# A change to a kernel

A Trainium2 kernel in Tile for eight cores. Each change is traced through the code before it is run; then its result is given, and at the end why.

## The inputs

From the reference program:

~~~python
kernel_name = 'mk_adj_resnorm_d2_adj_r2_ae2b60'
_drawn_inputs = setup_float32
def setup_float32(seed: int=0):
    np.random.seed(seed)
    _w = jnp.asarray
    def _rec_inputs():
        import jax
        import jax.numpy as jnp
        _gk = jax.random.key(0)
        x = -0.000929 + 1 * jax.random.normal(jax.random.fold_in(_gk, 1), (4096, 128), jnp.float32)
        _a = jax.random.bernoulli(jax.random.fold_in(_gk, 2), 0.00390625, (4096, 4096))
        _a = jnp.logical_or(_a, jnp.eye(4096, dtype=bool))
        _af = _a.astype(jnp.float32)
        _af = _af * jax.random.uniform(jax.random.fold_in(_gk, 3), (4096, 4096), jnp.float32, 0.05, 1)
        adj = _af
        return (x, adj)
    x, adj = _rec_inputs()
    def _L0_gnn_setup():
        import jax, jax.numpy as jnp
        import numpy as np
        N = 4096
        H = 128
        key = jax.random.key(0)
        k_x, k_A, k_W = jax.random.split(key, 3)
        x = jax.random.normal(k_x, (N, H), dtype=jnp.float32)
        A = jax.random.uniform(k_A, (N, N), dtype=jnp.float32)
        alpha = jnp.array([0.5], dtype=jnp.float32)
        bound = 1.0 / np.sqrt(H)
        W = jax.random.uniform(k_W, (H, H), dtype=jnp.float32, minval=-bound, maxval=bound)
        b = jnp.zeros((H,), dtype=jnp.float32)
        t = jnp.zeros((1,), dtype=jnp.float32)
        return {'t': t, 'x': x, 'A': A, 'alpha': alpha, 'W': W, 'b': b}
    _L0_gnn_all = _L0_gnn_setup()
    _L0_gnn_in = {k: v for k, v in _L0_gnn_all.items() if k in ('t', 'alpha', 'W', 'b')}
    del _L0_gnn_all
    def _L1_gnn_setup():
        import jax, jax.numpy as jnp
        import numpy as np
        K = 5
        TAU = 0.5
        N = 4096
        IN_DIM = 128
        OUT_DIM = 128
        def _cheb_coeff(k_order: int, tau: float) -> jnp.ndarray:
            ks = jnp.arange(k_order, dtype=jnp.float32)
            x_k = jnp.cos(jnp.pi * (ks + 0.5) / k_order)
            return 2.0 / k_order * jnp.exp(-tau * x_k)
        key = jax.random.key(0)
        k1, k2, k3 = jax.random.split(key, 3)
        x = jax.random.normal(k1, (N, IN_DIM), dtype=jnp.float32)
        laplacian = jax.random.normal(k2, (N, N), dtype=jnp.float32) / np.sqrt(N)
        limit = np.sqrt(6.0 / (IN_DIM + OUT_DIM))
        theta = jax.random.uniform(k3, (K, IN_DIM, OUT_DIM), dtype=jnp.float32, minval=-limit, maxval=limit)
        return {'x': x, 'laplacian': laplacian, 'theta': theta}
    _L1_gnn_all = _L1_gnn_setup()
    _L1_gnn_in = {k: v for k, v in _L1_gnn_all.items() if k in ('theta',)}
    del _L1_gnn_all
    return {'x': x, 'adj': adj, 'L0_gnn_t': _L0_gnn_in['t'], 'L0_gnn_alpha': _L0_gnn_in['alpha'], 'L0_gnn_W': _L0_gnn_in['W'], 'L0_gnn_b': _L0_gnn_in['b'], 'L1_gnn_theta': _L1_gnn_in['theta']}
def setup_float32(seed=0):
    import zlib
    import numpy as np
    out = dict(_drawn_inputs(seed))
    spreads = {'L0_gnn_b': (0.0, 0.1)}
    factors = {}
    for name, (base, spread) in spreads.items():
        noise = np.random.default_rng([zlib.crc32(name.encode()), seed]).standard_normal(out[name].shape)
        drawn = base * np.exp(spread * noise) if base else spread * noise
        out[name] = jnp.asarray(drawn.astype(out[name].dtype))
    for name, factor in factors.items():
        out[name] = (out[name] * factor).astype(out[name].dtype)
    return out
def setup_inputs():
    return {k: jnp.asarray(v).astype(jnp.bfloat16) for k, v in setup_float32(0).items()}
~~~

## The kernel

This version passes the check below.

~~~python
import math
from concourse import bass
from concourse import mybir
NC = 8
P = 128
D = 128
N = 4096
RPC = N // NC
IB = RPC // P
NCH = N // P
K = 5
TAU = 0.5
EPS = 1e-5
BF = mybir.dt.bfloat16
F32 = mybir.dt.float32
ALU = mybir.AluOpType
ACT = mybir.ActivationFunctionType
ENG = mybir.EngineType
def input_shard_spec():
    rows = (("core_a", "core_b", "hbm"), None)
    return {"adj": rows}
NB = 4
CB = NCH // NB
LOADS = "A00 A01 X0 A02 A03 X1 X2 X3 a W t4 b A10 A11 A12 A13 A20 A21 A22 A23 A30 A31 A32 A33 th".split()
COST = {"W": 182, "a": 56, "A": 794, "X": 794, "b": 182, "t4": 182, "th": 728}
def plan(loads=LOADS, first=9866, own_at=19300):
    arrive, t, idx = {}, first, {}
    for n, l in enumerate(loads):
        c = COST.get(l) or COST[l[0]]
        t += c
        if t > own_at and "own" not in arrive:
            t += 728
            arrive["own"] = t + 1300
        arrive[l] = t + 1270
        idx[l] = n
    steps = {}
    def add(name, eng, dur, deps, prio, alloc=False, frees=None, at=0):
        engs = dur if isinstance(dur, dict) else {eng: dur}
        steps[name] = dict(engs=engs, deps=deps, prio=prio, alloc=alloc, frees=frees, at=at)
    PE_V, V_PE, VV = 190, 170, 130
    add(("small",), "v", 140, [], -50, at=arrive["a"])
    add(("xd",), "p", 2800, [(("V", 0, 0), 0)], -30)
    add(("xT",), "t", 264, [], 3, alloc=True, at=arrive["own"])
    add(("xTc",), "s", 620, [(("xT",), PE_V), (("small",), VV)], 3, frees=("xT",))
    add(("W",), "t", 66, [], idx["W"], alloc=True, at=arrive["W"])
    add(("Wc",), "s", 158, [(("W",), PE_V)], -60, frees=("W",))
    add(("thp",), "t", 66, [], 6, alloc=True, at=arrive["t4"])
    add(("th4",), "v", 190, [(("thp",), PE_V)], -10, frees=("thp",))
    add(("xm",), "v", 550, [(("xd",), 0)], 4, at=arrive["own"])
    add(("xs",), "p", 100, [(("xm",), 150)], -10)
    for i in range(IB):
        add(("xn", i), "p", 492, [(("xs",), 100)], -10)
    for k in range(K - 1):
        add(("th", k), "v", 100, [], 50 - k, at=arrive["th"])
    for i in range(IB):
        for t_ in range(IB):
            n = idx[f"A{i}{t_}"]
            at = arrive[f"A{i}{t_}"]
            add(("V", i, t_), "v", 602, [], n, at=at)
            add(("rs", i, t_), "s", 950, [], n, at=at)
            for b in range(NB):
                deps = [(("V", i, t_), V_PE)]
                if i == 3:
                    deps.append((("ab", 0), V_PE))
                if b or t_:
                    deps.append((("m", i, t_, b - 1) if b else ("m", i, t_ - 1, NB - 1), 0))
                add(("m", i, t_, b), "t", 200, deps, 20 * i + t_, at=arrive[f"X{b}"])
        last = ("m", i, IB - 1, NB - 1)
        c = -100 + i
        add(("deg", i), "t", 260, [(("rs", i, t_), V_PE) for t_ in range(IB)], c, alloc=True)
        add(("ab", i), "v", 263, [(("m", i, t_, NB - 1), PE_V) for t_ in range(IB)] + [(("xTc",), 200), (("small",), VV)], c)
        add(("dg", i), "v", 90, [(("deg", i), PE_V), (("small",), VV)], c, frees=("deg", i))
        add(("i1", i), "v", 70, [(("dg", i), VV)], c + 5)
        add(("i2", i), "v", 75, [(("i1", i), VV)], c + 5)
        add(("i3", i), "v", 70, [(("i2", i), VV)], c + 5)
        add(("w", i), "t", 66, [(("ab", i), V_PE), (("Wc",), V_PE)], c, alloc=True)
        add(("u", i), "v", 263, [(("w", i), PE_V), (("i3", i), VV)], c, frees=("w", i))
        add(("z", i), "v", 202, [(("u", i), VV), (("xn", i), VV)], c)
        add(("zt", i), "t", 66, [(("z", i), V_PE)], c, alloc=True)
        add(("zc", i), "s", 158, [(("zt", i), PE_V)], c, frees=("zt", i))
        add(("e4", i), "t", 66, [(("zc", i), V_PE), (("th4",), V_PE)], c, alloc=True)
        add(("bs", i), "v", 202, [(("z", i), VV)], c)
        add(("ba", i), "v", 75, [(("bs", i), VV)], c)
        add(("sq", i), "s", 188, [(("ba", i), VV)], c)
        add(("rc", i), "v", 75, [(("sq", i), VV)], c)
        add(("ec", i), "s", 260, [(("e4", i), PE_V), (("rc", i), VV)], c, frees=("e4", i))
        add(("ap", i), "v", 256, [(("rc", i), VV)], c + 20)
        add(("x1", i), "t", 66, [(("ap", i), V_PE)], c, alloc=True)
        add(("xc", i), "s", 158, [(("x1", i), PE_V)], c + 20, frees=("x1", i))
        add(("send", 0, i), "p", 150, [(("ec", i), 100)], c)
    pre = [(0, 0), (1, 0), (0, 1), (1, 1), (0, 2), (1, 2), (2, 0), (2, 1)]
    post = [(0, 3), (1, 3), (2, 2), (2, 3), (3, 0), (3, 1), (3, 2), (3, 3)]
    for s in range(4):
        if s == 3:
            pre, post = pre[:6], post[:2] + pre[6:] + post[2:]
        for i in range(IB):
            dep = [(("fin", s - 2, i), V_PE)] if s > 1 else [(("xc", k), V_PE) for k in range(IB)] if s else []
            if s == 0 and i:
                dep = [(("ab", i), V_PE)]
            add(("base", s, i), "t", 66, dep + [(("xc", i), V_PE)] + [(("th", 3 - s), V_PE)], 1000 + 100 * s + 10 + i / 10)
            for g in range(IB):
                o = (pre + post).index((i, g))
                if s == 0:
                    o = g * 3 + i if i < 3 else 12 + g
                o += 10 if o >= 8 else 0
                d = [(("send", s, g), 2250)] + ([(("V", i, t_), V_PE) for t_ in range(IB)] if s == 0 else [])
                for hf in range(2):
                    add(("unit", s, i, g, hf), "t", 264, dep + d, 1000 + 100 * s + o)
            parts = [(("unit", s, i, g, hf), PE_V) for g in range(IB) for hf in range(2)] + [(("base", s, i), PE_V)]
            c = -200 + i
            if s < 3:
                add(("fin", s, i), "v", 263, parts, c)
                add(("send", s + 1, i), "p", 150, [(("fin", s, i), 100)], c)
            else:
                if i < 2:
                    add(("pf", i), "p", 900, [(("fin", 1, i), VV), (("ap", i), VV)], 100 + i, at=0)
                    add(("fin", 3, i), "v", 202, parts + [(("pf", i), VV)], c)
                    add(("fbs", i), "v", 202, [(("fin", 3, i), VV)], c)
                else:
                    add(("res", i), "t", 132, dep + [(("fin", 1, i), V_PE), (("xc", i), V_PE)], 1310)
                    add(("fbs", i), "v", 220, parts + [(("res", i), PE_V)], c)
                add(("fba", i), "v", 75, [(("fbs", i), VV)], c)
                add(("fsq", i), "s", 188, [(("fba", i), VV)], c)
                add(("frc", i), "v", 75, [(("fsq", i), VV)], c)
                add(("fap", i), "v", 256, [(("frc", i), VV)], c)
                add(("fsend", i), "p", 150, [(("fap", i), 100)], c)
    free = {"t": 11900, "v": 9500, "s": 12000, "p": 9500}
    ended, order = {}, []
    banks = {f"tp{k}": 0 for k in range(4)} | {"acc3": 0}
    holds = {}
    todo = dict(steps)
    rank = {n: j for j, n in enumerate(steps)}
    while todo:
        best = None
        for name, st in todo.items():
            if any(d not in ended for d, _ in st["deps"]):
                continue
            ready = max([st["at"]] + [ended[d] + l for d, l in st["deps"]])
            bank = None
            if st["alloc"]:
                avail = [(t, k) for k, t in banks.items() if t is not None]
                if not avail:
                    continue
                t, bank = min(avail)
                ready = max(ready, t)
            elif "acc3" in banks and name[:3] in (("unit", 0, 0), ("base", 0, 0)):
                if banks["acc3"] is None:
                    continue
                ready = max(ready, banks["acc3"])
            for e, dur in st["engs"].items():
                begin = max(ready, free[e])
                if e == "t":
                    dur = dur * 1.62 if begin < 13400 else dur * 0.81 if begin < 17000 else dur
                key = (begin, st["prio"], begin + dur, rank[name])
                if best is None or key < best[0]:
                    best = (key, name, e, begin, dur, bank)
        _, name, e, begin, dur, bank = best
        ended[name] = free[e] = begin + dur
        st = todo.pop(name)
        if bank:
            banks[bank], holds[name] = None, bank
        elif name[:3] in (("unit", 0, 0), ("base", 0, 0)):
            banks.pop("acc3", None)
        if st["frees"]:
            banks[holds[st["frees"]]] = begin + dur + 150
        order.append((begin, name, e, bank))
    order.sort(key=lambda o: o[0])
    return order, ended
def _coeffs():
    return [2.0 / K * math.exp(-TAU * math.cos(math.pi * (k + 0.5) / K)) for k in range(K)]
def kernel(tc, ins, outs):
    nc = tc.nc
    x, adj = ins["x"], ins["adj"]
    W, bvec, alpha, theta = ins["L0_gnn_W"], ins["L0_gnn_b"], ins["L0_gnn_alpha"], ins["L1_gnn_theta"]
    out = outs[0]
    ck = _coeffs()
    LCH = 16
    with (
        tc.sbuf_pool(name="big", bufs=1) as big,
        tc.sbuf_pool(name="sm", bufs=1) as sm,
        tc.sbuf_pool(name="wk", bufs=4) as wk,
        tc.psum_pool(name="aps", bufs=1) as aps,
        tc.manual_schedule(engines={ENG.PE, ENG.DVE, ENG.Activation, ENG.Pool}),
    ):
        A = [[big.tile([P, 1024], BF, name=f"A{i}_{t}") for t in range(IB)] for i in range(IB)]
        AT = [big.tile([P, NCH // 2, P, 2], BF, name=f"AT{i}") for i in range(IB)]
        XS = [big.tile([P, CB, D], BF, name=f"XS{n}") for n in range(NB)]
        junk = [big.tile([P, 1024], BF, name=f"junk{k}") for k in range(2)]
        rows = sm.tile([P, IB, IB], F32, name="rows")
        spread = sm.tile([P, P + 3], F32, name="spread")
        x_sb = sm.tile([P, IB, D], BF, name="x_sb")
        w_sb = sm.tile([P, D], BF, name="w_sb")
        b_sb = sm.tile([P, D], BF, name="b_sb")
        a_sb = sm.tile([P, 1], BF, name="a_sb")
        th4_sb = sm.tile([P, D], BF, name="th4_sb")
        th_sb = sm.tile([P, K - 1, D], BF, name="th_sb")
        adj_v = adj[:, :].rearrange("(n i t) (a c) -> i t a n c", n=32, i=IB, a=4)
        x_v = x[:, :].rearrange("(p k) d -> p k d", k=NCH)
        ident = sm.tile([P, P], BF, name="ident")
        warm = sm.tile([P, P], BF, name="warm")
        eps_t = sm.tile([P, 1], F32, name="eps_t")
        sq = sm.tile([P, 1], F32, name="sq")
        nc.vector.memset(warm[:], 0.0)
        nc.gpsimd.memset(ident[:], 0.0)
        nc.gpsimd.affine_select(
            out=ident[:], in_=ident[:], compare_op=ALU.not_equal, fill=1.0, base=0, pattern=[[-1, P]], channel_multiplier=1
        )
        nc.vector.memset(eps_t[:], EPS)
        nc.scalar.activation(out=sq[:], in_=eps_t[:], func=ACT.Sqrt, bias=eps_t[:, 0:1])
        pid = nc.gpsimd.partition_id()
        for l in LOADS:
            if l[0] == "A":
                i, t = int(l[1]), int(l[2])
                nc.sync.dma_start(out=A[i][t][:], in_=adj_v[i, t])
            elif l[0] == "X":
                n = int(l[1])
                nc.sync.dma_start(out=XS[n][:], in_=x_v[:, n * CB : (n + 1) * CB, :])
            elif l == "b":
                nc.sync.dma_start(out=b_sb[:], in_=bvec[:].partition_broadcast(P))
            elif l == "W":
                nc.sync.dma_start(out=w_sb[:], in_=W[:, :])
            elif l == "a":
                nc.sync.dma_start(out=a_sb[:], in_=alpha[:].partition_broadcast(P))
            elif l == "t4":
                nc.sync.dma_start(out=th4_sb[:], in_=theta[K - 1, :, :])
            else:
                nc.sync.dma_start(out=th_sb[:], in_=theta[: K - 1, :, :].rearrange("k d o -> d k o"))
        wps = aps.tile([P, 512], F32, name="tp0", tag="tp0")
        def filler(n):
            for _ in range(n):
                nc.tensor.matmul(out=wps[:, :P], lhsT=warm[:], rhs=warm[:], start=True, stop=True)
        nhalf = sm.tile([P, P], BF, name="nhalf")
        nc.vector.tensor_scalar(out=nhalf[:], in0=ident[:], scalar1=-0.5, scalar2=None, op0=ALU.mult)
        cen = sm.tile([P, P], BF, name="cen")
        nc.vector.tensor_scalar(out=cen[:], in0=ident[:], scalar1=-1.0 / D, scalar2=None, op0=ALU.add)
        xm_t = sm.tile([P, IB], F32, name="xm_t")
        xcen = sm.tile([P, IB, D], F32, name="xcen")
        nc.gpsimd.memset(spread[:], 0.0)
        for a in range(4):
            nc.gpsimd.affine_select(
                out=spread[:], in_=spread[:], compare_op=ALU.not_equal, fill=1.0, base=3 - P * a, pattern=[[-1, P + 3]], channel_multiplier=4
            )
        filler(26)
        a_f = sm.tile([P, 1], F32, name="a_f")
        oma = sm.tile([P, 1], F32, name="oma")
        xoT = sm.tile([P, IB, P], BF, name="xoT")
        eall = [big.tile([P, IB, CB, D], BF, name=f"eall{s}") for s in range(4)]
        yall = [big.tile([P, CB, D], BF, name=f"yall{i}") for i in range(IB)]
        ths = sm.tile([P, K, D], BF, name="ths")
        wT = sm.tile([P, D], BF, name="wT")
        x1b = sm.tile([P, IB, D], BF, name="x1b")
        x1T = sm.tile([P, RPC], BF, name="x1T")
        e = [sm.tile([P, IB, D], BF, name=f"e{s}") for s in range(4)]
        yb = sm.tile([P, IB, D], BF, name="yb")
        out_v = out[:, :].rearrange("(p k i t) d -> i p k (t d)", p=P, k=2, i=IB)
        with tc.collective(
            replica_groups=[list(range(NC))],
            shared_outs=[t[:] for t in yall + eall],
            sems=16 + 4,
        ) as cc:
            sem = cc.sems
            acc = {}
            tmp = {}
            bank = None
            def ps_bf():
                return aps.tile([P, 1024], BF, name=bank, tag=bank)
            def ps_f():
                return aps.tile([P, 512], F32, name=bank, tag=bank)
            def work(name, cols, dt=F32):
                return wk.tile([P, cols], dt, name=name, tag=name)
            def small(e):
                nc.vector.tensor_copy(out=a_f[:], in_=a_sb[:])
                nc.vector.tensor_scalar(out=oma[:], in0=a_sb[:], scalar1=-1.0, scalar2=1.0, op0=ALU.mult, op1=ALU.add)
            def xT(e):
                tmp["xT"] = ps_bf()
                for i in range(IB):
                    nc.tensor.transpose(out=tmp["xT"][:, i * P : (i + 1) * P], in_=x_sb[:, i, :], identity=ident[:])
            def xTc(e):
                nc.scalar.activation(
                    out=xoT[:].rearrange("p i m -> p (i m)"), in_=tmp["xT"][:, : IB * P], func=ACT.Copy, scale=oma[:, 0:1]
                )
            def rs(e, i, t):
                nc.scalar.activation(out=junk[t % 2][:], in_=A[i][t][:], func=ACT.Identity, accum_out=rows[:, i, t : t + 1])
            def deg(e, i):
                tmp["deg", i] = ps_f()
                for t in range(IB):
                    nc.tensor.matmul(
                        out=tmp["deg", i][:, :1], lhsT=spread[:, 3 - t : 3 - t + P], rhs=rows[:, i, t : t + 1], start=t == 0, stop=t == IB - 1
                    )
            def V(e, i, t):
                dst = AT[i][:].bitcast(F32).rearrange("p k (n t) u -> p k n (t u)", t=IB)[:, :, :, t]
                src = A[i][t][:].bitcast(F32).rearrange("p (n k) -> p k n", k=NCH // 2)
                tmp["V", i, t] = nc.vector.transpose(out=dst, in_=src)
            def xd(e):
                own_v = x[bass.ds(pid * RPC, RPC), :].rearrange("(n i t) d -> i n t d", n=32, i=IB)
                for i in range(IB):
                    ld = nc.gpsimd.dma_start(out=x_sb[:, i, :], in_=own_v[i])
                    if i == 0:
                        tc.add_manual_dep(
                            ld.ins, tmp["V", 0, 0].ins.name, mybir.DependencyInfo(mybir.DependencyClass.Sync, mybir.DependencyReason.DATA),
                            reason="order of the DMA queues",
                        )
            def chunk(i, k):
                return AT[i][:, k // 2, :, k % 2]
            def W_(e):
                tmp["W"] = ps_bf()
                nc.tensor.transpose(out=tmp["W"][:, :P], in_=w_sb[:], identity=ident[:])
            def Wc(e):
                nc.scalar.copy(out=wT[:], in_=tmp["W"][:, :P])
            def thp(e):
                tmp["thp"] = ps_f()
                nc.tensor.matmul(out=tmp["thp"][:, :D], lhsT=cen[:], rhs=th4_sb[:], start=True, stop=True)
            def xm(e):
                nc.vector.tensor_reduce(out=xm_t[:], in_=x_sb[:], axis=mybir.AxisListType.X, op=ALU.add)
            def xs(e):
                nc.gpsimd.tensor_scalar(out=xm_t[:], in0=xm_t[:], scalar1=-1.0 / D, scalar2=None, op0=ALU.mult)
            def xn(e, i):
                nc.gpsimd.tensor_scalar(out=xcen[:, i, :], in0=x_sb[:, i, :], scalar1=xm_t[:, i : i + 1], scalar2=None, op0=ALU.add)
            def th4(e):
                nc.vector.tensor_scalar(out=ths[:, 4, :], in0=tmp["thp"][:, :D], scalar1=2.0 * ck[4], scalar2=None, op0=ALU.mult)
            def th(e, k):
                nc.vector.tensor_scalar(out=ths[:, k, :], in0=th_sb[:, k, :], scalar1=ck[k], scalar2=None, op0=ALU.mult)
            def m(e, i, t, b):
                if t == 0 and b == 0:
                    acc[i] = aps.tile([P, 512], F32, name=f"acc{i % 3}", tag=f"acc{i % 3}")
                o = acc[i][:, :P].rearrange("p (n t) -> p n t", t=IB)[:, :, t]
                for k in range(CB):
                    nc.tensor.matmul(
                        out=o, lhsT=XS[b][:, k, :], rhs=chunk(i, b * CB + k)[:, t::IB],
                        start=(b == 0 and k == 0), stop=(b == NB - 1 and k == CB - 1),
                    )
            def ab(e, i):
                tmp["ab", i] = work("ab", D, BF)
                nc.vector.scalar_tensor_tensor(
                    out=tmp["ab", i][:], in0=acc[i][:, :D], scalar=a_f[:, 0:1], in1=xoT[:, i, :], op0=ALU.mult, op1=ALU.add
                )
            def dg(e, i):
                tmp["dg", i], tmp["inv", i] = work("dg", 1), work("inv", 1)
                nc.vector.tensor_scalar(
                    out=tmp["dg", i][:], in0=tmp["deg", i][:, :1], scalar1=a_f[:, 0:1], scalar2=oma[:, 0:1], op0=ALU.mult, op1=ALU.add
                )
            def i1(e, i):
                d_ = tmp["dg", i][:]
                nc.vector.scalar_tensor_tensor(out=tmp["inv", i][:], in0=d_, scalar=0.0, in1=d_, op0=ALU.is_equal, op1=ALU.add)
            def i2(e, i):
                nc.vector.reciprocal(out=tmp["inv", i][:], in_=tmp["inv", i][:])
            def i3(e, i):
                v_ = tmp["inv", i][:]
                nc.vector.scalar_tensor_tensor(out=v_, in0=tmp["dg", i][:], scalar=0.0, in1=v_, op0=ALU.not_equal, op1=ALU.mult)
            def w(e, i):
                tmp["wp", i] = ps_f()
                nc.tensor.matmul(out=tmp["wp", i][:, :D], lhsT=tmp["ab", i][:], rhs=wT[:], start=True, stop=True)
            def u(e, i):
                tmp["u", i] = work("u", D)
                nc.vector.scalar_tensor_tensor(
                    out=tmp["u", i][:], in0=tmp["wp", i][:, :D], scalar=tmp["inv", i][:, 0:1], in1=b_sb[:], op0=ALU.mult, op1=ALU.add
                )
            def z(e, i):
                tmp["z", i] = work("z", D, BF)
                nc.vector.scalar_tensor_tensor(out=tmp["z", i][:], in0=tmp["u", i][:], scalar=0.0, in1=xcen[:, i, :], op0=ALU.max, op1=ALU.add)
            def zt(e, i):
                tmp["zp", i] = ps_bf()
                nc.tensor.transpose(out=tmp["zp", i][:, :P], in_=tmp["z", i][:], identity=ident[:])
            def zc(e, i):
                tmp["zT", i] = work("zT", D, BF)
                nc.scalar.copy(out=tmp["zT", i][:], in_=tmp["zp", i][:, :P])
            def bs(e, i, k="z"):
                tmp["st", i] = work("st", 6)
                nc.vector.bn_stats(out=tmp["st", i][:], in_=tmp[k, i][:, :])
            def ba(e, i):
                tmp["mv", i], tmp["rs", i] = work("mv", 2), work("rs", 1)
                nc.vector.bn_aggr(out=tmp["mv", i][:], in_=tmp["st", i][:])
            def sq_(e, i):
                nc.scalar.activation(out=tmp["rs", i][:], in_=tmp["mv", i][:, 1:2], func=ACT.Sqrt, bias=eps_t[:, 0:1])
            def rc(e, i):
                tmp["rc", i] = nc.vector.reciprocal(out=tmp["rs", i][:], in_=tmp["rs", i][:])
            def ap(e, i, k="z", dst=None):
                nc.vector.tensor_scalar(
                    out=(dst or x1b)[:, i, :], in0=tmp[k, i][:, :], scalar1=tmp["mv", i][:, 0:1], scalar2=tmp["rs", i][:, 0:1],
                    op0=ALU.subtract, op1=ALU.mult,
                )
            def x1(e, i):
                tmp["xp", i] = ps_bf()
                nc.tensor.transpose(out=tmp["xp", i][:, :P], in_=x1b[:, i, :], identity=ident[:])
            def xc(e, i):
                nc.scalar.copy(out=x1T[:, i * P : (i + 1) * P], in_=tmp["xp", i][:, :P])
            def e4(e, i):
                tmp["ep", i] = ps_f()
                nc.tensor.matmul(out=tmp["ep", i][:, :D], lhsT=tmp["zT", i][:], rhs=ths[:, 4, :], start=True, stop=True)
            def ec(eng, i):
                nc.scalar.activation(out=e[0][:, i, :], in_=tmp["ep", i][:, :D], func=ACT.Copy, scale=tmp["rs", i][:, 0:1])
            def send(eng, s, i):
                inc = cc.remote_dma_broadcast_einops(
                    eall[s][:, i, :, :], e[s][:, i, :], remote_sem=sem[s * 4 + i], repeat="R (p c) f -> S (R p) c f", sizes={"c": CB}
                )
                cc.wait_inc(sem[s * 4 + i], inc, acquire=[eall[s][:, i, :, :]])
            group = {}
            def piece(s, i):
                need = 11 if s == 3 and i > 1 else 9
                if (s, i) not in group:
                    tag = f"tp{i}" if s % 2 else f"acc{(3, 1, 2, 0)[i]}"
                    group[s, i] = [aps.tile([P, 512], F32, name=tag, tag=tag), 0]
                group[s, i][1] += 1
                return group[s, i][0][:, :D], group[s, i][1] == 1, group[s, i][1] == need
            def base(eng, s, i):
                o, first, last = piece(s, i)
                nc.tensor.matmul(out=o, lhsT=x1T[:, i * P : (i + 1) * P], rhs=ths[:, 3 - s, :], start=first, stop=last)
            def unit(eng, s, i, g, hf):
                o, first, last = piece(s, i)
                for t in range(4):
                    nc.tensor.matmul(
                        out=o, lhsT=chunk(i, 16 * hf + 4 * g + t), rhs=eall[s][:, g, 4 * hf + t, :],
                        start=first and t == 0, stop=last and t == 3,
                    )
            tt = sm.tile([P, IB, D], F32, name="tt")
            def pf(eng, i):
                nc.gpsimd.tensor_scalar(out=tt[:, i, :], in0=e[2][:, i, :], scalar1=-0.5, scalar2=None, op0=ALU.mult)
                nc.gpsimd.tensor_tensor(out=tt[:, i, :], in0=tt[:, i, :], in1=x1b[:, i, :], op=ALU.add)
            def fin(eng, s, i):
                a = group[s, i][0][:, :D]
                if s == 0:
                    nc.vector.tensor_scalar(out=e[1][:, i, :], in0=a, scalar1=2.0, scalar2=None, op0=ALU.mult)
                elif s == 1:
                    nc.vector.scalar_tensor_tensor(out=e[2][:, i, :], in0=a, scalar=2.0, in1=e[0][:, i, :], op0=ALU.mult, op1=ALU.subtract)
                elif s == 2:
                    nc.vector.scalar_tensor_tensor(out=e[3][:, i, :], in0=e[1][:, i, :], scalar=-0.5, in1=a, op0=ALU.mult, op1=ALU.add)
                else:
                    tmp["z2", i] = work("z2", D)
                    nc.vector.tensor_tensor(out=tmp["z2", i][:], in0=tt[:, i, :], in1=a, op=ALU.add)
            def res(eng, i):
                for lhsT, rhs in [(x1T[:, i * P : (i + 1) * P], ident[:]), (nhalf[:], e[2][:, i, :])]:
                    o, first, last = piece(3, i)
                    nc.tensor.matmul(out=o, lhsT=lhsT, rhs=rhs, start=first, stop=last)
            def fbs(eng, i):
                if i > 1:
                    tmp["z2", i] = group[3, i][0][:, :D]
                bs(eng, i, "z2")
            def fsend(eng, i):
                inc = cc.remote_dma_broadcast_einops(
                    yall[i][:], yb[:, i, :], remote_sem=sem[16 + i], repeat="R (p c) f -> S (R p) c f", sizes={"c": CB}
                )
                cc.wait_inc(sem[16 + i], inc, acquire=[yall[i][:]])
                nc.sync.dma_start(out=out_v[i], in_=yall[i][:].rearrange("p (k t) d -> p k (t d)", k=2))
            emit = {
                "small": small, "xT": xT, "xTc": xTc, "rs": rs, "deg": deg, "V": V, "xd": xd, "W": W_, "Wc": Wc, "th4": th4, "th": th, "m": m,
                "ab": ab, "dg": dg, "i1": i1, "i2": i2, "i3": i3, "w": w, "u": u, "z": z,
                "bs": bs, "ba": ba, "sq": sq_, "rc": rc, "frc": rc, "zt": zt, "zc": zc, "thp": thp, "xm": xm, "xs": xs, "xn": xn, "ap": ap, "x1": x1, "xc": xc, "e4": e4, "ec": ec,
                "send": send, "base": base, "unit": unit, "pf": pf, "fin": fin, "fsend": fsend,
                "fbs": fbs, "res": res, "fba": ba, "fsq": sq_,
                "fap": lambda eng, i: ap(eng, i, "z2", yb),
            }
            for _, (name, *args), eng, bank in plan()[0]:
                emit[name](eng, *args)
~~~

## The check

Each version is built for the chip and then run in the instruction-level simulator with its race detector on. The run must end, and the outputs must be finite and agree with the reference within bounds. A version can fail by a data race, a semaphore race, a deadlock, NaN or inf, wrong values, a read of memory that it has not written, or a refusal by the build. The simulator fills memory that was never written with NaN and refuses most reads of bytes that still belong to an earlier tile. Tile gives a tile its slot at its first write; tiles of one tag take their slots in the order in which the code first writes them, while other ready work may be reordered; a deadlock over slots is found when the kernel is built. The race detector takes semaphore waits and drains, with what follows from them, as order. Queue order serves between TensorE's matmuls and transposes, except in the row-tile case below; on another engine it does not order a compute instruction's write after an earlier compute instruction's read, whatever the distance. It also counts as data races, when nothing orders them, two engines on one PSUM bank and 32-partition quadrant, reads included; two matmuls from different row tiles of one tiling mode into one bank and quadrant; and two Pool instructions in which different Q7 cores both read or both write the same 16 partitions, the cores being counted from each operand's start partition. A wait on an engine's compute instruction covers its earlier compute instructions. Most reads of SBUF or PSUM bytes last written under another tensor's name are refused, padding included.

## Change 1, to the kernel above

~~~diff
--- before.py
+++ after.py
@@ -23,6 +23,8 @@
 CB = NCH // NB
 LOADS = "A00 A01 X0 A02 A03 X1 X2 X3 a W t4 b A10 A11 A12 A13 A20 A21 A22 A23 A30 A31 A32 A33 th".split()
 COST = {"W": 182, "a": 56, "A": 794, "X": 794, "b": 182, "t4": 182, "th": 728}
+def split(i):
+    return [(0, 2), (2, 4)] if i < 3 else [(0, 2), (2, 3), (3, 4)]
 def plan(loads=LOADS, first=9866, own_at=19300):
     arrive, t, idx = {}, first, {}
     for n, l in enumerate(loads):
@@ -46,10 +48,10 @@
     add(("Wc",), "s", 158, [(("W",), PE_V)], -60, frees=("W",))
     add(("thp",), "t", 66, [], 6, alloc=True, at=arrive["t4"])
     add(("th4",), "v", 190, [(("thp",), PE_V)], -10, frees=("thp",))
-    add(("xm",), "v", 550, [(("xd",), 0)], 4, at=arrive["own"])
+    add(("xm",), "s", 1400, [(("xd",), 0)], 4, at=arrive["own"])
     add(("xs",), "p", 100, [(("xm",), 150)], -10)
     for i in range(IB):
-        add(("xn", i), "p", 492, [(("xs",), 100)], -10)
+        add(("xn", i), "p", 574, [(("xs",), 100)], -10)
     for k in range(K - 1):
         add(("th", k), "v", 100, [], 50 - k, at=arrive["th"])
     for i in range(IB):
@@ -57,25 +59,30 @@
             n = idx[f"A{i}{t_}"]
             at = arrive[f"A{i}{t_}"]
             add(("V", i, t_), "v", 602, [], n, at=at)
-            add(("rs", i, t_), "s", 950, [], n, at=at)
-            for b in range(NB):
-                deps = [(("V", i, t_), V_PE)]
-                if i == 3:
-                    deps.append((("ab", 0), V_PE))
-                if b or t_:
-                    deps.append((("m", i, t_, b - 1) if b else ("m", i, t_ - 1, NB - 1), 0))
-                add(("m", i, t_, b), "t", 200, deps, 20 * i + t_, at=arrive[f"X{b}"])
-        last = ("m", i, IB - 1, NB - 1)
+            if i == 3:
+                add(("rs", i, t_), "s", 1040, [], n, at=at)
+        seq = [(h, b) for h in range(len(split(i))) for b in range(NB)]
+        for j, (h, b) in enumerate(seq):
+            t0, t1 = split(i)[h]
+            deps = [(("V", i, t_), V_PE) for t_ in range(t0, t1)]
+            if i == 3:
+                deps.append((("ab", 0), V_PE))
+            if j:
+                deps.append((("m", i, *seq[j - 1]), 0))
+            add(("m", i, h, b), "t", 264 if t1 - t0 == 2 else 205, deps, 20 * i + t0 + (1 if t1 - t0 == 2 else 0), at=arrive[f"X{b}"])
+        last = ("m", i, *seq[-1])
         c = -100 + i
-        add(("deg", i), "t", 260, [(("rs", i, t_), V_PE) for t_ in range(IB)], c, alloc=True)
-        add(("ab", i), "v", 263, [(("m", i, t_, NB - 1), PE_V) for t_ in range(IB)] + [(("xTc",), 200), (("small",), VV)], c)
+        if i == 3:
+            add(("hl", i), "p", 330, [(("rs", i, t_), V_PE) for t_ in range(IB)], c)
+        add(("deg", i), "t", 200 if i == 3 else 800, [(("hl", i), V_PE) if i == 3 else (last, 0)], c, alloc=True)
+        add(("ab", i), "s", 251, [(last, PE_V), (("small",), VV)], c)
         add(("dg", i), "v", 90, [(("deg", i), PE_V), (("small",), VV)], c, frees=("deg", i))
         add(("i1", i), "v", 70, [(("dg", i), VV)], c + 5)
         add(("i2", i), "v", 75, [(("i1", i), VV)], c + 5)
         add(("i3", i), "v", 70, [(("i2", i), VV)], c + 5)
-        add(("w", i), "t", 66, [(("ab", i), V_PE), (("Wc",), V_PE)], c, alloc=True)
+        add(("w", i), "t", 132, [(("xTc",), V_PE), (("ab", i), V_PE), (("Wc",), V_PE)], c, alloc=True)
         add(("u", i), "v", 263, [(("w", i), PE_V), (("i3", i), VV)], c, frees=("w", i))
-        add(("z", i), "v", 202, [(("u", i), VV), (("xn", i), VV)], c)
+        add(("z", i), "v" if i == 3 else "p", 202 if i == 3 else 550, [(("u", i), VV), (("xn", i), VV)], c)
         add(("zt", i), "t", 66, [(("z", i), V_PE)], c, alloc=True)
         add(("zc", i), "s", 158, [(("zt", i), PE_V)], c, frees=("zt", i))
         add(("e4", i), "t", 66, [(("zc", i), V_PE), (("th4",), V_PE)], c, alloc=True)
@@ -84,7 +91,7 @@
         add(("sq", i), "s", 188, [(("ba", i), VV)], c)
         add(("rc", i), "v", 75, [(("sq", i), VV)], c)
         add(("ec", i), "s", 260, [(("e4", i), PE_V), (("rc", i), VV)], c, frees=("e4", i))
-        add(("ap", i), "v", 256, [(("rc", i), VV)], c + 20)
+        add(("ap", i), "p", 550, [(("rc", i), VV)], c + 20)
         add(("x1", i), "t", 66, [(("ap", i), V_PE)], c, alloc=True)
         add(("xc", i), "s", 158, [(("x1", i), PE_V)], c + 20, frees=("x1", i))
         add(("send", 0, i), "p", 150, [(("ec", i), 100)], c)
@@ -186,8 +193,9 @@
         AT = [big.tile([P, NCH // 2, P, 2], BF, name=f"AT{i}") for i in range(IB)]
         XS = [big.tile([P, CB, D], BF, name=f"XS{n}") for n in range(NB)]
         junk = [big.tile([P, 1024], BF, name=f"junk{k}") for k in range(2)]
-        rows = sm.tile([P, IB, IB], F32, name="rows")
-        spread = sm.tile([P, P + 3], F32, name="spread")
+        rows = sm.tile([P, IB], F32, name="rows")
+        rows2 = sm.tile([P, 2, IB], BF, name="rows2")
+        spread = sm.tile([P, P + 3], BF, name="spread")
         x_sb = sm.tile([P, IB, D], BF, name="x_sb")
         w_sb = sm.tile([P, D], BF, name="w_sb")
         b_sb = sm.tile([P, D], BF, name="b_sb")
@@ -233,6 +241,8 @@
         nc.vector.tensor_scalar(out=nhalf[:], in0=ident[:], scalar1=-0.5, scalar2=None, op0=ALU.mult)
         cen = sm.tile([P, P], BF, name="cen")
         nc.vector.tensor_scalar(out=cen[:], in0=ident[:], scalar1=-1.0 / D, scalar2=None, op0=ALU.add)
+        ones = sm.tile([P, 1], BF, name="ones")
+        nc.vector.memset(ones[:], 1.0)
         xm_t = sm.tile([P, IB], F32, name="xm_t")
         xcen = sm.tile([P, IB, D], F32, name="xcen")
         nc.gpsimd.memset(spread[:], 0.0)
@@ -280,13 +290,18 @@
                     out=xoT[:].rearrange("p i m -> p (i m)"), in_=tmp["xT"][:, : IB * P], func=ACT.Copy, scale=oma[:, 0:1]
                 )
             def rs(e, i, t):
-                nc.scalar.activation(out=junk[t % 2][:], in_=A[i][t][:], func=ACT.Identity, accum_out=rows[:, i, t : t + 1])
+                nc.scalar.activation(out=junk[t % 2][:], in_=A[i][t][:], func=ACT.Identity, accum_out=rows[:, t : t + 1])
             def deg(e, i):
                 tmp["deg", i] = ps_f()
-                for t in range(IB):
-                    nc.tensor.matmul(
-                        out=tmp["deg", i][:, :1], lhsT=spread[:, 3 - t : 3 - t + P], rhs=rows[:, i, t : t + 1], start=t == 0, stop=t == IB - 1
-                    )
+                if i < 3:
+                    pairs = [(chunk(i, k), ones[:]) for k in range(NCH)]
+                else:
+                    pairs = [(spread[:, 3 - t : 3 - t + P], rows2[:, h, t : t + 1]) for t in range(IB) for h in range(2)]
+                for k, (lhsT, rhs) in enumerate(pairs):
+                    nc.tensor.matmul(out=tmp["deg", i][:, :1], lhsT=lhsT, rhs=rhs, start=k == 0, stop=k == len(pairs) - 1)
+            def hl(e, i):
+                nc.gpsimd.tensor_copy(out=rows2[:, 0, :], in_=rows[:])
+                nc.gpsimd.tensor_tensor(out=rows2[:, 1, :], in0=rows[:], in1=rows2[:, 0, :], op=ALU.subtract)
             def V(e, i, t):
                 dst = AT[i][:].bitcast(F32).rearrange("p k (n t) u -> p k n (t u)", t=IB)[:, :, :, t]
                 src = A[i][t][:].bitcast(F32).rearrange("p (n k) -> p k n", k=NCH // 2)
@@ -311,7 +326,8 @@
                 tmp["thp"] = ps_f()
                 nc.tensor.matmul(out=tmp["thp"][:, :D], lhsT=cen[:], rhs=th4_sb[:], start=True, stop=True)
             def xm(e):
-                nc.vector.tensor_reduce(out=xm_t[:], in_=x_sb[:], axis=mybir.AxisListType.X, op=ALU.add)
+                for i in range(IB):
+                    nc.scalar.activation(out=junk[0][:, :D], in_=x_sb[:, i, :], func=ACT.Identity, accum_out=xm_t[:, i : i + 1])
             def xs(e):
                 nc.gpsimd.tensor_scalar(out=xm_t[:], in0=xm_t[:], scalar1=-1.0 / D, scalar2=None, op0=ALU.mult)
             def xn(e, i):
@@ -320,20 +336,19 @@
                 nc.vector.tensor_scalar(out=ths[:, 4, :], in0=tmp["thp"][:, :D], scalar1=2.0 * ck[4], scalar2=None, op0=ALU.mult)
             def th(e, k):
                 nc.vector.tensor_scalar(out=ths[:, k, :], in0=th_sb[:, k, :], scalar1=ck[k], scalar2=None, op0=ALU.mult)
-            def m(e, i, t, b):
-                if t == 0 and b == 0:
+            def m(e, i, h, b):
+                if h == 0 and b == 0:
                     acc[i] = aps.tile([P, 512], F32, name=f"acc{i % 3}", tag=f"acc{i % 3}")
-                o = acc[i][:, :P].rearrange("p (n t) -> p n t", t=IB)[:, :, t]
+                t0, t1 = split(i)[h]
+                o = acc[i][:, :P].rearrange("p (n t) -> p n t", t=IB)[:, :, t0:t1]
                 for k in range(CB):
                     nc.tensor.matmul(
-                        out=o, lhsT=XS[b][:, k, :], rhs=chunk(i, b * CB + k)[:, t::IB],
+                        out=o, lhsT=XS[b][:, k, :], rhs=chunk(i, b * CB + k).rearrange("p (n t) -> p n t", t=IB)[:, :, t0:t1],
                         start=(b == 0 and k == 0), stop=(b == NB - 1 and k == CB - 1),
                     )
             def ab(e, i):
                 tmp["ab", i] = work("ab", D, BF)
-                nc.vector.scalar_tensor_tensor(
-                    out=tmp["ab", i][:], in0=acc[i][:, :D], scalar=a_f[:, 0:1], in1=xoT[:, i, :], op0=ALU.mult, op1=ALU.add
-                )
+                nc.scalar.activation(out=tmp["ab", i][:], in_=acc[i][:, :P], func=ACT.Copy, scale=a_f[:, 0:1])
             def dg(e, i):
                 tmp["dg", i], tmp["inv", i] = work("dg", 1), work("inv", 1)
                 nc.vector.tensor_scalar(
@@ -349,7 +364,8 @@
                 nc.vector.scalar_tensor_tensor(out=v_, in0=tmp["dg", i][:], scalar=0.0, in1=v_, op0=ALU.not_equal, op1=ALU.mult)
             def w(e, i):
                 tmp["wp", i] = ps_f()
-                nc.tensor.matmul(out=tmp["wp", i][:, :D], lhsT=tmp["ab", i][:], rhs=wT[:], start=True, stop=True)
+                nc.tensor.matmul(out=tmp["wp", i][:, :D], lhsT=xoT[:, i, :], rhs=wT[:], start=True, stop=False)
+                nc.tensor.matmul(out=tmp["wp", i][:, :D], lhsT=tmp["ab", i][:], rhs=wT[:], start=False, stop=True)
             def u(e, i):
                 tmp["u", i] = work("u", D)
                 nc.vector.scalar_tensor_tensor(
@@ -357,7 +373,9 @@
                 )
             def z(e, i):
                 tmp["z", i] = work("z", D, BF)
-                nc.vector.scalar_tensor_tensor(out=tmp["z", i][:], in0=tmp["u", i][:], scalar=0.0, in1=xcen[:, i, :], op0=ALU.max, op1=ALU.add)
+                (nc.vector if e == "v" else nc.gpsimd).scalar_tensor_tensor(
+                    out=tmp["z", i][:], in0=tmp["u", i][:], scalar=0.0, in1=xcen[:, i, :], op0=ALU.max, op1=ALU.add
+                )
             def zt(e, i):
                 tmp["zp", i] = ps_bf()
                 nc.tensor.transpose(out=tmp["zp", i][:, :P], in_=tmp["z", i][:], identity=ident[:])
@@ -375,7 +393,7 @@
             def rc(e, i):
                 tmp["rc", i] = nc.vector.reciprocal(out=tmp["rs", i][:], in_=tmp["rs", i][:])
             def ap(e, i, k="z", dst=None):
-                nc.vector.tensor_scalar(
+                (nc.vector if e == "v" else nc.gpsimd).tensor_scalar(
                     out=(dst or x1b)[:, i, :], in0=tmp[k, i][:, :], scalar1=tmp["mv", i][:, 0:1], scalar2=tmp["rs", i][:, 0:1],
                     op0=ALU.subtract, op1=ALU.mult,
                 )
@@ -442,7 +460,7 @@
                 cc.wait_inc(sem[16 + i], inc, acquire=[yall[i][:]])
                 nc.sync.dma_start(out=out_v[i], in_=yall[i][:].rearrange("p (k t) d -> p k (t d)", k=2))
             emit = {
-                "small": small, "xT": xT, "xTc": xTc, "rs": rs, "deg": deg, "V": V, "xd": xd, "W": W_, "Wc": Wc, "th4": th4, "th": th, "m": m,
+                "small": small, "xT": xT, "xTc": xTc, "rs": rs, "deg": deg, "hl": hl, "V": V, "xd": xd, "W": W_, "Wc": Wc, "th4": th4, "th": th, "m": m,
                 "ab": ab, "dg": dg, "i1": i1, "i2": i2, "i3": i3, "w": w, "u": u, "z": z,
                 "bs": bs, "ba": ba, "sq": sq_, "rc": rc, "frc": rc, "zt": zt, "zc": zc, "thp": thp, "xm": xm, "xs": xs, "xn": xn, "ap": ap, "x1": x1, "xc": xc, "e4": e4, "ec": ec,
                 "send": send, "base": base, "unit": unit, "pf": pf, "fin": fin, "fsend": fsend,
~~~

### Trace

1. Diff, in order.
 - `split(i)`: new; two column pairs for i<3, three pieces for i=3.
 - Plan: `xm` moves DVE to ACT; `xn` duration only; `rs` only for i=3; `m` keyed (i, h, b) instead of (i, t, b); new `hl` on Pool; `deg` follows the last `m` for i<3; `ab` moves to ACT; `w` gains `xTc`; `z` goes to Pool for i<3; `ap` goes to Pool.
 - Tiles: `rows` [P,4] F32, `rows2` [P,2,4] BF, `spread` BF, `ones` [P,1] BF.
 - Bodies: `rs`, `deg`, `hl`, `xm`, `m`, `ab`, `w`, `z`, `ap`; `emit` gains `hl`. No semaphore count or pool tag changes.

2. `split` and `m` shapes. For i=0: h=0 gives t0,t1 = 0,2. `o` is acc0's first 128 columns seen as [P,32,4], sliced to [P,32,2]. The moving operand is `chunk(0, 0)`, a [P,128] view with element step 2, split to [P,32,4] and sliced to [P,32,2]. Both name rows 4n and 4n+1, so the column map is unchanged. For i=3, h=2 gives [P,32,1] on both sides. N is 64 or 32, within one bank.

3. Do the `start` flags of two column groups in one bank destroy each other? `start` is set at b=0, k=0 of each h. The Trainium skill's PSUM page says such a matmul clears the bank's written-bits, not its data, and an open group there would then be overwritten. Trip h=0: b=0..3 runs 32 matmuls into columns t=0,1 and finishes. Trip h=1 starts next, clears the bits and writes t=2,3; the old sums stay as data. Overlap is excluded by `deps.append((("m", i, *seq[j - 1]), 0))`, which chains (0,0),(0,1),…,(1,3), and PE runs in emitted order. For i=3 the chain has 12 links. After the last link all 128 columns hold full sums.

4. Are the read AT columns written? `m(i,h,b)` depends on V(i,t) for t in range(t0,t1). V writes `[:, :, :, t]`, exactly the columns sliced. X arrival only sets plan time; the XS DMA is emitted before the loop, so its real wait is Tile's. Closed.

5. Accumulator slots. `acc[i]` is made at h=0, b=0, the first link. acc[3] shares tag acc0 with acc[0]; `deps.append((("ab", 0), V_PE))` puts the ACT reader of acc[0] earlier in the code than acc[3]'s first write. Group (0,3), also on acc0, comes after `ab` 3 by `dep = [(("ab", i), V_PE)]`; groups (0,1) and (0,2) likewise. Dropping the list of four `m` dependencies from `ab` loses nothing, because `last` ends the chain.

6. `ab` on ACT: PSUM F32 [P,128] to SBUF bf16, func Copy with a pointer scale, the form `xTc` already has. `a_f` is written by `small`, a listed dependency. `xoT` is now added in `w`: start=True, stop=False with `xoT`, then start=False, stop=True with `ab`, same bank and columns, adjacent on PE. The first sets the bits and the second adds. The sum is (xoT + alpha·acc)·W as before; rounding to bf16 happens per term instead of once. `xTc` and `Wc` are both dependencies of `w`, so both writers are emitted earlier.

7. `deg`, i<3. k=0: lhsT chunk(i,0) [K=128 neighbours, M=128 rows], rhs `ones` [128,1], start. k=16: neither flag. k=31: stop. Output [128 rows,1] is the row sum over 32×128=4096 columns. Row order equals that of `unit`, which uses the same chunk as lhsT, so it fits `u`'s per-partition scalar. All four V(i,t) precede `last`. `ones` is memset on DVE before the loop.

8. `deg`, i=3. Does the four-way spread still match? The ones lie at c = 4p+3−128a = 4n+3; slice 3−t moves that to 4n+t. 0 and 1 are exact in bf16. `rows2[:, 0]` is the rounded sum and `rows2[:, 1]` the remainder, so eight matmuls restore the sum to about 16 bits. Both operands are bf16. All four `rs` write columns t=0..3 of `rows`, and `hl` depends on all four. The old `rows[:, i, t]` indices have no user left.

9. `hl` on Pool reads its own result. Consecutive Pool instructions are no barrier between cores, but both operate from partition 0, so each core reads its own partitions, and Tile adds the wait on the written tile. Mixed F32/bf16 inputs stand in `pf` too. All operands are SBUF.

10. `xm` on ACT: four activations put fp32 sums into `xm_t[:, i:i+1]`, one per i, covering what `xs` reads. Output goes to `junk[0][:, :128]`, shared with `rs`; nobody reads junk, and its writers are all ACT. The x_sb DMAs come from `xd`, a dependency, so they are emitted earlier. Identity is a filler in every activation set, so no set is missed.

11. `z` and `ap` on Pool. Could a PSUM operand reach GpSimd? `u`, `xcen`, `z`, `mv`, `rs` are all SBUF work or sm tiles. `ap` is shared with `fap`, whose z2 is PSUM for i>1; `fap` is added as "v" and the lambda passes that eng, so it stays on DVE. Parameter `e` hides the outer tile list within `z` and `ap`, which do not use that list. Two pointer scalars in `ap` are both F32. The Trainium skill does not say whether GpSimd takes a `scalar_tensor_tensor` form; no printed line forbids it. Every operand starts at partition 0, so Pool cores do not cross.

12. Work slots: bufs=4. Tags z, u, ab, dg, inv see i=0..3 once. st, mv, rs see eight; slot 0 of `mv` returns after `ap` 0 on Pool, long before `fba` 0, which needs every send.

13. Can the tp banks deadlock? `deg` frees through `dg`; `w` frees through `u`, which needs deg of the same i. For i<3 `deg` is ready at `last`, before `ab` and hence `w`; for i=3 at most four `w` could hold banks, but earlier ones drain with their own deg. A bank is reissued only at the reader's end plus 150. Group (1,i) on tp{i} is outside the accounting: base(1,i) needs all `xc`. From z(3): bs, ba, sq, rc take about 930, so `ec` comes near 1200, while Pool `ap`, x1 and xc end near 2000. Hence `ec` is emitted first; the slower `ap` widens that margin.

14. Space falls: `spread` loses 262 bytes, `rows` shrinks, and `rows2` and `ones` are tiny. Every plan name has an `emit` entry.

15. Weighing: no fault was found. Riskiest new access: the pairwise `m` writes sharing a bank, closed by the chain on `seq[j - 1]`. Left over are the Pool form of `scalar_tensor_tensor` at build and rounding. The forecast is a pass.

Verdict before the run: it passes the check (chance of passing: 83 in 100).

### Result

The version was refused by the build.

~~~text
ValueError: I-534: Engine Pool is invalid for TensorScalarPtr instruction. Must be DVE. A scalar_tensor_tensor runs only on the Vector engine (DVE), and the compiler refuses the program. Use nc.vector.scalar_tensor_tensor
~~~

## Trying a fix

The message says that a `scalar_tensor_tensor`, lowered as TensorScalarPtr, stands on Pool and may run only on DVE. In `z`, the plan of change 1 gives engine "p" for i < 3, and `(nc.vector if e == "v" else nc.gpsimd).scalar_tensor_tensor(` then picks `nc.gpsimd`; only z(3) stays on DVE. Step 11 asked about this form and took it as allowed. The other calls of it, in `u`, `i1`, `i3` and `fin`, name `nc.vector`. The Pool `tensor_scalar` in `ap` is another builder, and `xn` already passes with a pointer scalar there. A repair that keeps the aim must compute max(u, 0) + xcen on Pool with allowed forms. Two instructions, `tensor_scalar` then `tensor_tensor`, as in `pf`, do so; returning z(0..2) to DVE would undo part of the aim.

~~~diff
--- before.py
+++ after.py
@@ -374,7 +374,11 @@
             def z(e, i):
                 tmp["z", i] = work("z", D, BF)
-                (nc.vector if e == "v" else nc.gpsimd).scalar_tensor_tensor(
-                    out=tmp["z", i][:], in0=tmp["u", i][:], scalar=0.0, in1=xcen[:, i, :], op0=ALU.max, op1=ALU.add
-                )
+                if e == "v":
+                    nc.vector.scalar_tensor_tensor(
+                        out=tmp["z", i][:], in0=tmp["u", i][:], scalar=0.0, in1=xcen[:, i, :], op0=ALU.max, op1=ALU.add
+                    )
+                else:
+                    nc.gpsimd.tensor_scalar(out=tmp["u", i][:], in0=tmp["u", i][:], scalar1=0.0, scalar2=None, op0=ALU.max)
+                    nc.gpsimd.tensor_tensor(out=tmp["z", i][:], in0=tmp["u", i][:], in1=xcen[:, i, :], op=ALU.add)
             def zt(e, i):
                 tmp["zp", i] = ps_bf()
~~~

No `scalar_tensor_tensor` reaches Pool any more. The maximum goes back into the F32 tile `u`, which only `z` reads, so the single rounding to bf16 stays at the add. Both instructions start at partition 0 and touch SBUF alone; Tile orders the second after the first. No tile, bank or semaphore is added, and the plan's order is unchanged. The risk left is a later fault that the build had not reached, such as `ap` on Pool with two pointer scalars. Chance of passing: 85 in 100.

The patched version passed the check.

The run confirms that the build accepts `tensor_scalar` and `tensor_tensor` on Pool in `z`, the two-pointer `tensor_scalar` of `ap` as well, and that the check passes; the patched version was not run on a chip. The patch cures the fault and adds no order beyond its own two steps. It takes two Pool instructions where the refused version wrote one. The plan still books 550 for a Pool `z`, where `pf`, also two Pool instructions, has 900; the figure only steers the plan, that is the order in which the code is emitted and the banks it picks.

## Why change 1 failed

The form decides the case: a `scalar_tensor_tensor` exists on the Vector engine only, as the build's message states. Operand shapes, dtypes and memories do not enter into it, so SBUF operands that are legal for Pool do not help. Before the change `z` named `nc.vector` outright, and its plan line gave "v" for all four i.

On a chip. The build refuses this version, so no program exists and nothing reaches a chip.

The trace in hindsight. Step 11 stood on the very line and closed the point with "no printed line forbids it". That took the absence of a rule as permission. Step 15 then ranked the paired `m` writes as riskiest and left the Pool form as a remainder.

The printed kernel gave a warning: its Pool calls are `partition_id`, `memset`, `affine_select`, `tensor_scalar`, `tensor_tensor` and DMA work, and every `scalar_tensor_tensor` is on `nc.vector`. In `pf`, a scale followed by an add is written as two Pool instructions, where `fin` does the same kind of work on DVE in one. That is no proof, but it showed that no passing line had this form on Pool.

Step 14 holds: `spread` falls from 524 to 262 bytes per partition and `rows` from 64 to 16, while `rows2` adds 16 and `ones` 2, so the requested bytes fall.

Two smaller slips did not matter. Step 6 says that rounding to bf16 happens per term instead of once, but `xoT` was a bf16 tile before the change too; only the other rounding moves, from the sum to alpha·acc. Step 13 lets `xc` end near 2000, while the plan's own durations and delays put that end at about 2320 after `z` 3, which only widens the margin over `ec`.

To carry over. When a change moves an instruction to Pool, check that the instruction form exists on that engine, apart from whether its operands are legal there. A `scalar_tensor_tensor` is accepted on the Vector engine only.
